# A change to a kernel

A Trainium2 kernel in raw Bass. Each change is traced through the code before it is run; then its result is given, and at the end why.

## The inputs

From the reference program:

~~~python
kernel_name = 'mk_perceiver_d2_seqx_r8_8d0760'
~~~

The reference program's inputs, by name, type and shape:

~~~text
x: float32 [32, 64, 256]
ctx_512: float32 [32, 1601, 64]
L0_xattn_Wq: float32 [256, 256]
L0_xattn_Wkv_expand: float32 [512, 64]
L0_xattn_Wout: float32 [256, 256]
L0_attn_Wq: float32 [256, 256]
L0_attn_bq: float32 [256]
L0_attn_Wk: float32 [256, 256]
L0_attn_bk: float32 [256]
L0_attn_Wv: float32 [256, 256]
L0_attn_bv: float32 [256]
L0_attn_Wo: float32 [256, 256]
L0_attn_bo: float32 [256]
L0_ffn_w1: float32 [1024, 256]
L0_ffn_w2: float32 [256, 1024]
L1_xattn_Wq: float32 [2048, 256]
L1_xattn_w_kc_q: float32 [16, 128, 192]
L1_xattn_w_kc_kv: float32 [16, 128, 64]
L1_xattn_W_qr: float32 [16, 192, 64]
L1_xattn_W_kr: float32 [16, 64, 64]
L1_xattn_Wo: float32 [256, 2048]
L1_attn_Wq: float32 [256, 256]
L1_attn_Wk: float32 [256, 256]
L1_attn_Wv: float32 [256, 256]
L1_attn_Wo: float32 [256, 256]
L1_ffn_gate_w: float32 [16, 256]
L1_ffn_sgate_w: float32 [1, 256]
L1_ffn_w13: float32 [16, 352, 256]
L1_ffn_w2: float32 [16, 256, 176]
L1_ffn_shared_gate_up_w: float32 [1408, 256]
L1_ffn_shared_down_w: float32 [256, 704]
~~~

## The kernel

This version passes the check below. Parts that the changes do not touch are left out, as marked.

~~~python
import math
from contextlib import ExitStack
import numpy as np
import concourse.bass as bass
from concourse import mybir
F32 = mybir.dt.float32
F32R = mybir.dt.float32r
BF16 = mybir.dt.bfloat16
ALU = mybir.AluOpType
ACT = mybir.ActivationFunctionType
AX = mybir.AxisListType
P = 128
B, S, D = 32, 64, 256
NT = B * S // P
DC = D // P
H, DH = 16, 16
# ... lines 17 to 20 left out
SK = 1601
DCX = 64
# ... lines 23 to 28 left out
        self.engine, self.sem, self.base, self.n = engine, sem, 0, 0
# ... lines 30 to 39 left out
def rounds(engine, first, order, start=lambda r: None):
# ... lines 41 to 53 left out
def small_attention(nc, sb, pb, sem, kind, name, w, x_all, const, nth, steps_before):
    ident, identb, maskb, head4, onesbd = (const[k] for k in ("ident", "identb", "maskb", "head4", "onesbd"))
    G = range(SLOTS)
    before = nth * NT
# ... lines 58 to 66 left out
    prob = [sb(f"{name}_prob{g}", [P, H, S]) for g in G]
    rmax = [sb(f"{name}_rmax{g}", [P, H]) for g in G]
    probT = [sb(f"{name}_probT{g}", [P, NP, P]) for g in G]
    rden = [sb(f"{name}_rden{g}", [P, D]) for g in G]
# ... lines 71 to 74 left out
    if kind == "context":
        ctxT = [sb(f"{name}_ctxT{g}", [DCX, P]) for g in G]
# ... lines 77 to 86 left out
    s_ctx = sem("attention_ctx_tile")
# ... lines 88 to 97 left out
    s_exp = sem("attention_exp")
# ... lines 99 to 103 left out
    s_x = sem("attention_x_updated")
# ... lines 105 to 111 left out
    def is_first(r):
        return isinstance(r, int) and r == 0
    with nc.Block() as block:
        @block.gpsimd
        def _(pool):
# ... lines 117 to 120 left out
            with pool.Fori(0, ROUNDS) as r:
                for g in G:
                    if kind == "context":
                        pool.wait_ge(s_qk, LEAD + r * SLOTS)
                        pool.wait_ge(s_v, LEAD + r * SLOTS)
                        pool.tensor_copy(ctxT[g][:, :], w["ctx"][:, bass.ds((r * SLOTS + g) * P, P)])\
                            .then_inc(s_ctx, 1)
# ... lines 128 to 131 left out
                if kind == "bias":
                    for g in G:
                        x = x_all[:, bass.ds(r * SLOTS + g, 1), :]
                        pool.wait_ge(s_xn, r * SLOTS + before + g + 1)
                        pool.tensor_tensor(x, x, added[:, :].unsqueeze(1), ALU.add).then_inc(s_xb, 1)
        @block.tensor
        def _(pe):
# ... lines 139 to 146 left out
            def project(r, g):
                pe.wait_ge(s_xTc, r * SLOTS + before + g + 1)
                if kind == "context":
                    pe.wait_ge(s_ctx, r * SLOTS + before + g + 1)
# ... lines 151 to 182 left out
            def scores(r, g):
                pe.wait_ge(s_x, LEAD + r * SLOTS + before)
# ... lines 185 to 189 left out
                for c in range(DC):
                    for u in range(2):
                        rows = slice(S * u, S * u + S)
                        for b in range(2):
                            last = pe.matmul(score[g][S * b:S * b + S, u, c * D:(c + 1) * D],
                                             qT[g][rows, c, b * S:(b + 1) * S], kbd[g][rows, c, :, b * S:(b + 1) * S],
                                             start=False, stop=(c == DC - 1), skip_group_check=True)
                last.then_inc(s_sc, 1)
            def turn_probs(r, g):
                pe.wait_ge(s_exp, r * SLOTS + before + g + 1)
                for j in range(NP):
                    last = pe.transpose(score[g][:, j // 4, (j % 4) * P:(j % 4 + 1) * P],
                                        prob[g][:, 2 * j:2 * j + 2, :], ident[:, :])
# ... lines 203 to 232 left out
        def _(act):
# ... lines 234 to 240 left out
            def keep_v(r, g):
                act.wait_ge(s_v, LEAD + r * SLOTS + before + g + 1)
                if is_first(r):
# ... lines 244 to 257 left out
            def exps(r, g):
                act.wait_ge(s_shift, r * SLOTS + before + g + 1)
                act.activation(prob[g][:, :, :], prob[g][:, :, :], ACT.Exp, scale=DH ** -0.5).then_inc(s_exp, 1)
# ... lines 261 to 267 left out
        def _(dve):
            step = Steps(dve, s_dve)
            if nth == 0:
                dve.sem_inc(s_x, LEAD)
            if kind == "bias":
                dve.wait_ge(s_bo, 1)
                dve.tensor_tensor(added[:, :], front[0][:, 0:D], w["bo"][:, :], ALU.add).then_inc(s_boc, 1)
            def normalise(r, slot):
                if slot:
# ... lines 277 to 281 left out
                for g in G:
                    dve.tensor_scalar(mv[g][:, 1:2], mv[g][:, 1:2], EPS, None, ALU.add).then_inc(s_var, 1)
                for g in G:
                    dve.wait_ge(s_rstd, r * SLOTS + before + g + 1)
                    dve.tensor_scalar(xn[g][:, :], x[g], mv[g][:, 0:1], rstd[g][:, 0:1], ALU.subtract, ALU.mult)\
                        .then_inc(s_xn, 1)
            def keep_qk(r, g):
# ... lines 289 to 291 left out
                if kind == "bias":
                    dve.tensor_tensor(qk[g][:, :], front[g][:, :], w["bqk"][:, :], ALU.add).then_inc(s_qkc, 1)
                else:
# ... lines 295 to 297 left out
                    dve.tensor_tensor(t1[g][:, :], front[g][:, :], w["cos"][:, :], ALU.mult)
                    dve.tensor_tensor(t2p[:, :, 0], fp[:, :, 1], sn[:, :, 0], ALU.mult)
                    step.done(dve.tensor_tensor(t2p[:, :, 1], fp[:, :, 0], sn[:, :, 1], ALU.mult))
                    dve.tensor_tensor(qk[g][:, :], t1[g][:, :], t2[g][:, :], ALU.add).then_inc(s_qkc, 1)
            def shift(r, g):
# ... lines 303 to 305 left out
                dve.tensor_tensor(prob[g][:, :, :], sc, rmax[g][:, :].unsqueeze(2).broadcast_to([P, H, S]),
                                  ALU.subtract).then_inc(s_shift, 1)
            def scale_heads(r, g):
                dve.wait_ge(s_o, r * SLOTS + before + g + 1)
                step.done(dve.reciprocal(rden[g][:, :], score[g][:, 0, D:2 * D]))
                dve.tensor_tensor(headsT[g][:, :, :], score[g][:, 0, 0:D].rearrange("p (c t) -> p c t", c=DC),
                                  rden[g][:, :].rearrange("p (c t) -> p c t", c=DC), ALU.mult).then_inc(s_on, 1)
            def update_x(r, g):
# ... lines 314 to 317 left out
                dve.tensor_tensor(x, score[g][:, 1, 0:D].unsqueeze(1), x, ALU.add).then_inc(s_x, 1)
# ... lines 319 to 326 left out
CP = CH // 2
QW = CP * S
SKP = 1608
KQ = SKP // 4
NKT = -(-SK // P)
SKT = NKT * P
KROUNDS = 4
NSUM = NKT - 1
PIECES = 16
def context_weights(sb, prep_sb, a):
    kept = (sb("cx_wbig", [P, DC, CP, 2 * CQ]), sb("cx_mw", [P, CP, 2, 3, DCX]), sb("cx_wvo", [P, CP, D]))
    shapes = {"wq": [P, CH, D], "wkcq": [P, CH, CQ], "wqrT": [DCX, CH, 2, CQ], "wkrT": [DCX, CH, DCX],
              "wkckv": [P, CH, DCX], "woT": [P, CH, D]}
    raw = {key: prep_sb(f"cx_{key}", shape) for key, shape in shapes.items()}
    return kept, raw, [(raw[key][tuple(slice(None) for _ in shape)], a[f"cx_{key}"])
                       for key, shape in shapes.items()]
def absorb_weights(nc, sem, raw, wbig, mw, wvo):
    wq, wkcq, wqrT, wkrT, wkckv, woT = (raw[key] for key in ("wq", "wkcq", "wqrT", "wkrT", "wkckv", "woT"))
    with ExitStack() as prep:
        bank = [prep.enter_context(nc.psum_tensor(f"cx_prep{i}", [P, 512], F32)) for i in range(8)]
# ... lines 347 to 355 left out
        def rotated(pe, o, j):
            for cs in range(2):
                for e, tile, rows, cols in ((0, 0, slice(0, P), slice(0, P)), (0, 1, slice(0, 64), slice(P, CQ)),
                                            (1, 1, slice(64, P), slice(P, CQ)), (1, 2, slice(0, P), slice(0, P))):
                    at = (cs * 3 + tile) * DCX
                    last = pe.matmul(o[rows, at:at + DCX], wqrT[:, 2 * j + e, cs, cols], wkrT[:, 2 * j + e, :],
                                     start=True, stop=True)
            return last
        def values(pe, o, j):
            for e in range(2):
                last = pe.matmul(o[DCX * e:DCX * e + DCX, 0:D], wkckv[:, 2 * j + e, :], woT[:, 2 * j + e, :],
# ... lines 367 to 369 left out
        jobs += [(rotated, j, mw[:, j, :, :, :], 6 * DCX) for j in range(CP)]
# ... lines 371 to 384 left out
            @block.scalar
            def _(act):
                for n, (_, _, kept, w) in enumerate(jobs):
                    if n % 2 == 1:
                        act.wait_ge(s_made, n + 1)
                        act.copy(kept, bank[n % 8][:, 0:w]).then_inc(s_act, 1)
def context_attention(nc, sb, pb, sem, a, x_all, const, wbig, mw, wvo):
    ident = const["ident"]
    tab = sb("cx_tab", [P, 2, 3, S])
    kcos = sb("cx_kcos", [P, NKT, DCX])
    ksin = sb("cx_ksin", [P, NKT, DCX])
    ctx = sb("cx_ctx", [P, NKT, DCX])
    ctxr = sb("cx_ctxr", [P, NKT, DCX])
    kr = sb("cx_kr", [P, NKT, DCX])
    khl = sb("cx_khl", [P, NKT, 2, DCX])
    kp = [sb(f"cx_kp{i}", [P, SKT], F32R) for i in range(2)]
    k1 = [sb(f"cx_k1{i}", [P, SKP], F32R) for i in range(2)]
    k2 = [sb(f"cx_k2{i}", [P, SKP], F32R) for i in range(2)]
    kv = [sb(f"cx_kv{i}", [P, NKT, DCX]) for i in range(2)]
    q1 = [sb(f"cx_q1{i}", [P, 2, CP, S], F32R) for i in range(2)]
    q2 = [sb(f"cx_q2{i}", [P, 2, CP, S], F32R) for i in range(2)]
    qs = sb("cx_qs", [DCX, 2, CP, S])
    stats = sb("cx_stats", [P, 6])
    mv = sb("cx_mv", [P, 3])
    rstd = sb("cx_rstd", [P, 1])
# ... lines 410 to 425 stand in the diff
    st = [pb(f"cx_st{e}", [P, 512]) for e in range(2)]
    av = pb("cx_av", [P, 512])
    misc = pb("cx_misc", [P, 512])
    load(nc, sem("cx_loaded"), [(tab[:, :, :, :], a["cx_tab"]), (kcos[:, :, :], a["cx_kcos"]),
                                (ksin[:, :, :], a["cx_ksin"])])
    s_set = sem("cx_padding_set")
    s_one = sem("cx_ones_set")
    s_ctx = sem("cx_context_loaded")
    s_rope = sem("cx_context_turned")
    s_kr = sem("cx_keys_summed")
    s_kh = sem("cx_kh_kept")
    s_kl = sem("cx_kl_kept")
    s_kt = sem("cx_keys_transposed")
    s_kp = sem("cx_turned_keys_kept")
    s_kd = [sem("cx_even_keys_moved"), sem("cx_odd_keys_moved")]
    s_kv = sem("cx_kv_kept")
    s_var = sem("cx_variance")
    s_rstd = sem("cx_rstd_made")
    s_xn = sem("cx_normalised")
    s_xT = sem("cx_x_turned")
    s_xTc = sem("cx_xT_kept")
    s_big = sem("cx_big_queries")
    s_rot = sem("cx_queries_rotated")
    s_eff = sem("cx_queries_made")
    s_q1a = sem("cx_even_q1_kept")
    s_q2a = sem("cx_even_q2_kept")
    s_q1b = sem("cx_odd_q1_kept")
    s_q2b = sem("cx_odd_q2_kept")
    s_mx = sem("cx_max_scores")
    s_mr = sem("cx_max_reduced")
    s_nm = sem("cx_negated_max")
    s_row = sem("cx_max_row")
    s_rowk = sem("cx_max_row_kept")
# ... lines 459 to 465 stand in the diff
    s_hd = sem("cx_heads_scaled")
    s_out = sem("cx_out")
    s_x = sem("cx_x_updated")
    s_dve = sem("cx_dve_step")
    def nk(kt):
        return min(P, SK - kt * P)
    HEADS_AT = 2
    OUT_AT = 5
    SUM_AT = 4
    KH_AT = 6
    KL_AT = 7
    TURN_AT = 7
    QUERIES_AT = 7
    NORM_AT = 10
    NEGATE_AT = 9
    ROWS_AT = 11
    def pieces(e, kt, third):
        start, end = (9, 3 * NEGATE_AT + 3) if e else (4, 3 * QUERIES_AT)
        first = lambda k: min(max(0, -(-(k - start) * PIECES // (end - start))), PIECES)
        return range(first(3 * kt + third), first(3 * kt + third + 1))
    def slot(kt):
        return kt % RING if kt < NKT - 1 else RING
    def batches(engine, before, batch):
        before()
        batch(0, 0, 0, True, True, True)
# ... lines 491 to 496 left out
    def is_first(n):
        return isinstance(n, int) and n == 0
    with nc.Block() as block:
        @block.sync
        def _(sp):
            def fetch(n):
                sp.dma_start(ctx[:, :, :], a["cx_ctxN"][bass.ds(n, 1), :, :, :]).then_inc(s_ctx, 16)
                sp.dma_start(ctxr[:, :, :], a["cx_ctxrN"][bass.ds(n, 1), :, :, :]).then_inc(s_ctx, 16)
            def move(n, e):
                sp.wait_ge(s_kp, KROUNDS * (n + 1))
                if not isinstance(n, int) or n >= 2:
                    sp.wait_ge(s_st, (n - 1) * 2 * NKT)
                sp.dma_start(k1[e][:, :].bitcast(F32), kp[e][:, 0:SKP].bitcast(F32)).then_inc(s_kd[e], 16)
                sp.dma_start(k2[e][0:DCX, :].bitcast(F32), kp[e][0:DCX, 0:SKP].bitcast(F32)).then_inc(s_kd[e], 16)
            def before():
                fetch(0)
                sp.wait_ge(s_kr, 1)
                fetch(1)
                sp.wait_ge(s_set, 6)
                move(0, 0)
                sp.wait_ge(s_kr, 2)
                fetch(2)
            def batch(n, t, e, more, next, far):
                if next:
                    move(n + 1, 1 - e)
                if far:
                    sp.wait_ge(s_kr, n + 3)
                    fetch(n + 3)
# ... lines 525 to 547 stand in the diff
                    pool.memset(q2[i][DCX:P, :, :, :].bitcast(F32), 0.0).then_inc(s_set, 1)
                pool.wait_ge(s_set, 4)
                for i in range(2):
# ... lines 551 to 567 stand in the diff
            def turn_keys(n, r):
                if r == 0:
                    pe.wait_ge(s_kl, n + 1)
                else:
                    pe.wait_ge(s_kp, KROUNDS * n + r)
                for kt in range(4 * r, min(4 * r + 4, NKT)):
                    last = pe.transpose(misc[:, kt % 4 * P:(kt % 4 + 1) * P], khl[:, kt, :, :], ident[:, :])
                last.then_inc(s_kt, 1)
            def turn_x(t):
                pe.wait_ge(s_xn, t + 1)
                if not is_first(t):
                    pe.wait_ge(s_mr, 2 * t * PIECES)
                for c in range(DC):
                    last = pe.transpose(mx[0][:, 0, c * P:(c + 1) * P], xn[:, c * P:(c + 1) * P], ident[:, :])
                last.then_inc(s_xT, 1)
            def big(t, j):
                if j == 0:
                    pe.wait_ge(s_xTc, t + 1)
                if j >= 2:
                    pe.wait_ge(s_rot, t * CP + j - 1)
                for tile in range(3):
                    for c in range(DC):
                        last = pe.matmul(mx[j % 2][:, 0, tile * P:(tile + 1) * P],
                                         wbig[:, c, j, tile * P:(tile + 1) * P], xnT[:, c, :],
                                         start=(c == 0), stop=(c == DC - 1))
                last.then_inc(s_big, 1)
            def effective(t, j):
                pe.wait_ge(s_rot, t * CP + j + 1)
                at = (j % 4) * P
                for cs in range(2):
                    for i in range(2):
                        for e in range(2):
                            tile = (0, 2)[e] if i == 0 else 1
                            rows = slice(0, P) if i == 0 else slice(64 * e, 64 * e + 64)
                            last = pe.matmul(mx[j // 4][DCX * e:DCX * e + DCX, 1, at:at + P],
                                             mw[rows, j, cs, tile, :], turn[j % 2][rows, cs, tile, :, :],
# ... lines 604 to 610 left out
            def max_scores(t, n, e, i):
# ... lines 612 to 620 left out
                if not (is_first(n) and i < 2):
# ... lines 622 to 627 left out
            def max_rows(n, p):
                if p == 0:
                    pe.wait_ge(s_nm, n + 1)
                for i in range(4):
                    for part, (w, lo) in enumerate(((nmh, True), (nml, False))):
                        last = pe.matmul(mx[p][0:1, 0, i * P:(i + 1) * P], w[:, 4 * p + i:4 * p + i + 1], identb[:, :],
                                         start=(part == 0), stop=(part == 1))
                last.then_inc(s_row, 1)
            def scores(n, t, e, kt, p):
                keys = slice(kt * P, kt * P + nk(kt))
                g = 2 * kt + p
                if not (is_first(n) and g < 2):
                    pe.wait_ge(s_exp, n * 2 * NKT + g - 1)
                if g == 0:
                    pe.wait_ge(s_rowk, 2 * n + 2)
                    pe.wait_ge(s_kd[e], 32 * t + 32)
                pe.matmul(st[p][0:nk(kt), :], k1[e][:, keys], q1[e][:, p, :, :], start=True, stop=False)
                pe.matmul(st[p][0:nk(kt), :], k2[e][:, keys], q2[e][:, p, :, :], start=False, stop=True)\
                    .then_inc(s_st, 1)
            def values(n, e, kt):
                pe.wait_ge(s_exp, n * 2 * NKT + 2 * kt + 2)
                if kt == 0:
                    pe.wait_ge(s_kv, n + 1)
                    if not is_first(n):
                        pe.wait_ge(s_avk, n)
                for p in range(2):
                    last = pe.matmul(av[DCX * p:DCX * p + DCX, :], kv[e][0:nk(kt), kt, :],
# ... lines 655 to 665 stand in the diff
                for j in range(CP):
                    last = pe.matmul(misc[:, 0:D], heads[:, j, :, :], wvo[:, j, :],
                                     start=(j == 0), stop=(j == CP - 1))
                last.then_inc(s_out, 1)
            def before():
                pe.wait_ge(s_set, 6)
                pe.wait_ge(s_one, 1)
                for r in range(KROUNDS):
                    turn_keys(0, r)
                turn_x(0)
                for j in range(CP + 2):
                    queries(0, j)
                for i in range(PIECES):
                    max_scores(0, 0, 0, i)
                for r in range(KROUNDS):
                    turn_keys(1, r)
                max_rows(0, 0)
                max_rows(0, 1)
                scores(0, 0, 0, 0, 0)
                scores(0, 0, 0, 0, 1)
            def batch(n, t, e, more, next, far):
                for kt in range(NKT):
                    for third in range(3):
                        if third == 2:
                            values(n, e, kt)
                        elif kt + 1 < NKT:
                            scores(n, t, e, kt + 1, third)
                        elif next:
                            scores(n + 1, t + e, 1 - e, 0, third)
                        if more and e == 0 and third < 2 and 0 <= kt - QUERIES_AT <= CP // 2:
                            queries(t + 1, 2 * (kt - QUERIES_AT) + third)
                        if next:
                            for i in pieces(e, kt, third):
                                max_scores(t + e, n + 1, 1 - e, i)
                            if kt == ROWS_AT and third == 1:
                                max_rows(n + 1, 0)
                                max_rows(n + 1, 1)
                    if kt == QUERIES_AT - 1 and more and e == 0:
                        turn_x(t + 1)
                    if kt == 0 and not is_first(n):
                        denominators(n - 1)
                    if kt == OUT_AT and e == 0 and not is_first(n):
                        out(t - 1)
                    if 0 <= kt - TURN_AT < KROUNDS and more:
                        if kt == TURN_AT and not is_first(n):
                            if e == 0:
                                pe.wait_ge(s_x, t)
                            else:
                                pe.wait_ge(s_hd, n)
# ... lines 715 to 719 left out
        def _(act):
            def keep_kh(n):
                act.wait_ge(s_kr, n + 1)
                if not is_first(n):
                    act.wait_ge(s_kt, KROUNDS * n)
                act.copy(khl[:, :, 0, :].bitcast(F32R), kr[:, :, :]).then_inc(s_kh, 1)
            def keep_kv(n, e):
                act.wait_ge(s_kr, n + 1)
                if not isinstance(n, int) or n >= 2:
                    act.wait_ge(s_av, (n - 1) * NKT)
                act.copy(kv[e][:, :, :], kr[:, :, :]).then_inc(s_kv, 1)
            def keep_turned(n, t, e, r):
                act.wait_ge(s_kt, KROUNDS * n + r + 1)
                if r == 0 and (not isinstance(n, int) or n >= 2):
                    act.wait_ge(s_kd[e], 32 * t)
                w = P * (min(4 * r + 4, NKT) - 4 * r)
                act.copy(kp[e][:, 4 * r * P:4 * r * P + w], misc[:, 0:w]).then_inc(s_kp, 1)
# ... lines 737 to 739 left out
            def keep_queries(t, g):
                act.wait_ge(s_eff, t * CP + 4 * g + 4)
                if g == 0 and not is_first(t):
                    act.wait_ge(s_st, (2 * t - 1) * 2 * NKT)
                    act.wait_ge(s_q2b, t)
                for e in range(2):
                    q = mx[g][DCX * e:DCX * e + DCX, 1, :].rearrange("p (j b s) -> p j b s", b=2, s=S)
                    for up in range(2):
                        act.copy(q1[0][DCX * up:DCX * up + DCX, e, 4 * g:4 * g + 4, :], q[:, :, 0, :])
                    last = act.copy(qs[:, e, 4 * g:4 * g + 4, :], q[:, :, 1, :])
                last.then_inc(s_q1a, 1)
            def odd_queries(t):
                if not is_first(t):
                    act.wait_ge(s_st, 2 * t * 2 * NKT)
                for up in range(2):
                    last = act.copy(q1[1][DCX * up:DCX * up + DCX, :, :, :], qs[:, :, :, :])
                last.then_inc(s_q1b, 1)
            def exps(n, kt):
                rows = slice(0, nk(kt))
                for p in range(2):
                    act.wait_ge(s_st, n * 2 * NKT + 2 * kt + p + 1)
                    if p == 0 and not (is_first(n) and (kt < RING or kt == NKT - 1)):
                        if kt == NKT - 1:
                            use, m = n - 1, NKT - 1
                        elif kt < RING:
                            use, m = n - 1, NKT - 1 - RING + kt
# ... lines 766 to 773 stand in the diff
                act.copy(q2[e][DCX:DCX + 1, p, :, :], mx[p][0:1, 0, :]).then_inc(s_rowk, 1)
            def keep_summed(n):
                act.wait_ge(s_av, (n + 1) * NKT)
                if not is_first(n):
                    act.wait_ge(s_hd, n)
                act.copy(summed[:, :, :], av[:, :]).then_inc(s_avk, 1)
            def before():
                act.wait_ge(s_set, 6)
                keep_kh(0)
                keep_kv(0, 0)
                for r in range(KROUNDS):
                    keep_turned(0, 0, 0, r)
                keep_x(0)
                for g in range(2):
                    keep_queries(0, g)
                keep_kh(1)
                for r in range(KROUNDS):
                    keep_turned(1, 0, 1, r)
                keep_rows(0, 0, 0)
                keep_rows(0, 0, 1)
            def batch(n, t, e, more, next, far):
                for kt in range(NKT):
                    exps(n, kt)
                    if kt == 0 and not is_first(n):
                        keep_summed(n - 1)
                    if kt == 0 and e == 0:
                        odd_queries(t)
                    if kt in (0, 1) and more and e == 1:
                        keep_queries(t + 1, kt)
                    if kt == 1 and next:
                        keep_kv(n + 1, 1 - e)
                    if kt == KH_AT and more:
                        keep_kh(n + 2)
                    if kt == QUERIES_AT and more and e == 0:
                        keep_x(t + 1)
                    if 0 <= kt - TURN_AT - 1 < KROUNDS and more:
                        keep_turned(n + 2, t + 1, e, kt - TURN_AT - 1)
                    if kt == ROWS_AT and next:
                        keep_rows(n + 1, 1 - e, 0)
                        keep_rows(n + 1, 1 - e, 1)
            batches(act, before, batch)
            keep_summed(B - 1)
# ... lines 816 to 829 stand in the diff
                step.done(dve.bn_stats(stats[:, :], x))
                dve.memset(mv[:, 2:3], 0.0)
                step.done(dve.bn_aggr(mv[:, 0:2], stats[:, :]))
                dve.tensor_scalar(mv[:, 1:2], mv[:, 1:2], EPS, None, ALU.add).then_inc(s_var, 1)
            def normalise(t):
                x = x_all[:, bass.ds(t, 1), :]
                dve.wait_ge(s_rstd, t + 1)
                if not is_first(t):
                    dve.wait_ge(s_xT, t)
                dve.tensor_scalar(xn[:, :], x, mv[:, 0:1], rstd[:, 0:1], ALU.subtract, ALU.mult).then_inc(s_xn, 1)
            def rotate(t, j):
                dve.wait_ge(s_big, t * CP + j + 1)
                if j >= 2:
                    dve.wait_ge(s_eff, t * CP + j - 1)
                q = mx[j % 2][:, 0, 0:3 * P].rearrange("p (m b s) -> p m b s", b=2, s=S)
                for cs in range(2):
                    last = dve.tensor_tensor(turn[j % 2][:, cs, :, :, :], q,
                                             tab[:, cs, :, :].unsqueeze(2).broadcast_to([P, 3, 2, S]), ALU.mult)
                last.then_inc(s_rot, 1)
            def split(t, g):
                dve.wait_ge(s_q1a, 2 * t + g + 1)
                for e in range(2):
                    q = mx[g][DCX * e:DCX * e + DCX, 1, :].rearrange("p (j b s) -> p j b s", b=2, s=S)
                    last = dve.tensor_tensor(q2[0][0:DCX, e, 4 * g:4 * g + 4, :], q[:, :, 0, :],
                                             q1[0][0:DCX, e, 4 * g:4 * g + 4, :].bitcast(F32), ALU.subtract)
                last.then_inc(s_q2a, 1)
            def odd_queries(t):
                dve.wait_ge(s_q1b, t + 1)
                dve.tensor_tensor(q2[1][0:DCX, :, :, :], qs[:, :, :, :], q1[1][0:DCX, :, :, :].bitcast(F32),
                                  ALU.subtract).then_inc(s_q2b, 1)
            def reduce_max(n, i):
                dve.wait_ge(s_mx, n * PIECES + i + 1)
                dve.tensor_reduce(mhalf[:, i // 2, i % 2:i % 2 + 1], mx[i % 2][:, :, 0:KQ], AX.XY, ALU.max)\
                    .then_inc(s_mr, 1)
            def negate_max(n, base):
                step.start(base)
                dve.wait_ge(s_mr, (n + 1) * PIECES)
# ... lines 867 to 890 stand in the diff
                x = x_all[:, bass.ds(t, 1), :]
                dve.tensor_tensor(x, misc[:, 0:D].unsqueeze(1), x, ALU.add).then_inc(s_x, 1)
            def before():
                dve.memset(ones[:, :], 1.0)
# ... lines 895 to 909 stand in the diff
                    reduce_max(0, i)
                negate_max(0, 4)
            def batch(n, t, e, more, next, far):
# ... lines 913 to 920 stand in the diff
                            for i in pieces(e, kt, third):
                                reduce_max(n + 1, i)
                    if kt == 0 and e == 0:
                        odd_queries(t)
                    if kt in (1, 2) and more and e == 1:
                        split(t + 1, kt - 1)
                    if kt in (HEADS_AT, HEADS_AT + 1) and not is_first(n):
# ... lines 928 to 937 stand in the diff
                        negate_max(n + 1, base + 2 * e)
                    if kt == NORM_AT and far and e == 1:
                        gather(t + 2, base + 4)
                    if kt == NORM_AT + 2 and far and e == 1:
                        normalise(t + 2)
            batches(dve, before, batch)
            invert(B - 1, 0)
            invert(B - 1, 1)
            scale_heads(B - 1, 1)
            update_x(NT - 1)
def context_layout(inp, a, rows, spread):
    f = np.float32
    a["cx_wq"] = inp["L1_xattn_Wq"].reshape(CH, CK, D).transpose(1, 0, 2)
    odd = np.concatenate([np.arange(P, CQ), np.arange(P)])
    wkcq = inp["L1_xattn_w_kc_q"].transpose(1, 0, 2)
    a["cx_wkcq"] = np.stack([wkcq[:, 0::2], wkcq[:, 1::2][:, :, odd]], axis=2).reshape(CK, CH, CQ)
    wqr = inp["L1_xattn_W_qr"]
    a["cx_wqrT"] = np.stack([wqr, np.roll(wqr, HALF, axis=1)], axis=1).transpose(3, 0, 1, 2)
    a["cx_wkrT"] = inp["L1_xattn_W_kr"].transpose(2, 0, 1)
    a["cx_wkckv"] = inp["L1_xattn_w_kc_kv"].transpose(1, 0, 2)
    a["cx_woT"] = inp["L1_xattn_Wo"].reshape(D, CH, CK).transpose(2, 1, 0)
    def angles(n, dim):
        inv = f(1.0) / f(10000.0) ** (np.arange(0, dim, 2, dtype=f) / f(dim))
        g = np.arange(n, dtype=f)[:, None] * inv[None, :].astype(f)
        return np.repeat(np.cos(g), 2, axis=1).astype(f), np.repeat(np.sin(g), 2, axis=1).astype(f)
# ... lines 963 to 967 left out
    cos, sin = angles(SK, DCX)
    sin = sin * np.where(np.arange(DCX) < DCX // 2, -1.0, 1.0).astype(f)
    at = np.minimum(np.arange(SKT), SK - 1)
    def tiles(m):
        return np.moveaxis(m[..., at, :].reshape(m.shape[:-2] + (NKT, P, DCX)), -2, -3)
    a["cx_kcos"], a["cx_ksin"] = tiles(cos), tiles(sin)
    a["cx_ctxN"] = tiles(inp["ctx_512"])
    a["cx_ctxrN"] = tiles(np.roll(inp["ctx_512"], DCX // 2, axis=2))
def quantise_rows(dve, step, rows, q_out, amax, inv, back, tmp, signal):
    step.each(lambda g: dve.tensor_reduce(amax[g], rows[g], AX.X, ALU.max, apply_absolute_value=True))
    step.each(lambda g: dve.tensor_scalar(amax[g], amax[g], 1e-5, None, ALU.max))
    for g in range(SLOTS):
        dve.tensor_scalar(back[g], amax[g], 1.0 / 127.0, None, ALU.mult)
    step.each(lambda g: dve.reciprocal(inv[g], amax[g]))
    step.each(lambda g: dve.tensor_scalar(inv[g], inv[g], 127.0, None, ALU.mult))
    step.each(lambda g: dve.tensor_scalar(tmp[g], rows[g], inv[g], ROUND, ALU.mult, ALU.add))
    step.each(lambda g: dve.tensor_scalar(tmp[g], tmp[g], ROUND, 127.0, ALU.subtract, ALU.min))
    for g in range(SLOTS):
        dve.tensor_scalar(q_out[g], tmp[g], -128.0, None, ALU.max).then_inc(signal, 1)
def quantised_mlp(nc, sb, pb, sem, a, x_all, const, sem_later, later):
# ... lines 988 to 996 left out
    with ExitStack() as prep:
# ... lines 998 to 1008 left out
        ones = psb("f0_ones", [P, P])
# ... lines 1010 to 1017 left out
        with nc.Block() as block:
            @block.vector
            def _(dve):
                step = Steps(dve, s_step)
                dve.memset(ones[:, :], 1.0)
                dve.tensor_copy(identb[:, :], ident[:, :])
                for w, q, lo, n, width in ((w1, q1, 0, FC, D), (w2, q2, FC, DC, FF)):
                    sc, rc = asum[:, lo:lo + n], rec[:, lo:lo + n]
                    step.done(dve.tensor_reduce(sc, w[:, :, :], AX.X, ALU.add, apply_absolute_value=True))
                    step.done(dve.tensor_scalar(sc, sc, 1.0 / width, 1e-5, ALU.mult, ALU.max))
                    step.done(dve.reciprocal(rc, sc))
                    step.done(dve.tensor_tensor(w[:, :, :], w[:, :, :], rc.unsqueeze(2).broadcast_to([P, n, width]),
                                                ALU.mult))
                    step.done(dve.tensor_scalar(w[:, :, :], w[:, :, :], ROUND, ROUND, ALU.add, ALU.subtract))
                    step.done(dve.tensor_scalar(q[:, :, :], w[:, :, :], 1.0, -1.0, ALU.min, ALU.max))
                    for i in range(n):
                        last = dve.tensor_scalar(diag[:, lo + i, :], ident[:, :], asum[:, lo + i:lo + i + 1], None,
                                                 ALU.mult)
# ... lines 1036 to 1042 left out
            def _(pe):
# ... lines 1044 to 1048 left out
                for i in range(FC):
                    pe.matmul(s1ps[:, i * P:(i + 1) * P], ones[:, :], diag[:, i, :], start=True, stop=True)
                for i in range(DC):
                    last = pe.matmul(s2ps[:, i * P:(i + 1) * P], ones[:, :], diag[:, FC + i, :], start=True, stop=True)
# ... lines 1053 to 1081 left out
    s_x = sem("f0_x_updated")
    s_dve = sem("f0_dve_step")
    steps_ahead, dve_steps = 9, 16
    with nc.Block() as block:
# ... lines 1086 to 1093 left out
        def _(pe):
# ... lines 1095 to 1099 left out
            def up_product(r, g):
                pe.wait_ge(s_y1Tc, r * SLOTS + g + 1)
                if not (isinstance(r, int) and r == 0):
# ... lines 1103 to 1113 left out
            def down_product(r, g):
                pe.wait_ge(s_y2Tc, r * SLOTS + g + 1)
                if not (isinstance(r, int) and r == 0):
                    pe.wait_ge(s_x, r * SLOTS)
# ... lines 1118 to 1134 left out
        def _(dve):
            step = Steps(dve, s_dve)
            def normalise(r, slot):
                if slot:
# ... lines 1139 to 1143 left out
                for g in G:
                    dve.tensor_scalar(mv[g][:, 1:2], mv[g][:, 1:2], EPS, None, ALU.add).then_inc(s_var, 1)
                dve.wait_ge(s_rstd, r * SLOTS + SLOTS)
                step.each(lambda g: dve.tensor_scalar(xn[g][:, :], x[g], mv[g][:, 0:1], rstd[g][:, 0:1],
                                                      ALU.subtract, ALU.mult))
# ... lines 1149 to 1151 left out
            def hidden(r, g):
                dve.wait_ge(s_up, r * SLOTS + g + 1)
                dve.scalar_tensor_tensor(out=hid[g][:, :], in0=up[g][:, :], scalar=back[g][:, 0:1], in1=s1row[:, :],
                                         op0=ALU.mult, op1=ALU.mult).then_inc(s_hid, 1)
            def quantise_hidden(r, slot):
                if slot:
# ... lines 1158 to 1162 left out
            def update_x(r, g):
# ... lines 1164 to 1166 left out
                step.each(lambda g: dve.scalar_tensor_tensor(
                    out=tmp[g][:, 0:D], in0=front[g][:, 0:D], scalar=back[g][:, 1:2], in1=s2row[:, :],
                    op0=ALU.mult, op1=ALU.mult))
                for g in G:
                    x = x_all[:, bass.ds(r * SLOTS + g, 1), :]
                    dve.tensor_tensor(x, tmp[g][:, 0:D].unsqueeze(1), x, ALU.add).then_inc(s_x, 1)
# ... lines 1173 to 1183 left out
    before = sb("moe_before", [P, E, E])
# ... lines 1185 to 1188 left out
def experts_mlp(nc, sb, pb, sem, x_all, const, wgu, wd, wr, before):
# ... lines 1190 to 1204 left out
    RING = 3
    silu = [sb(f"moe_silu{i}", [P, FE]) for i in range(RING)]
    hid = sb("moe_hid", [P, NF])
    hidT = [sb(f"moe_hidT{i}", [P, 4, P]) for i in range(2)]
    gu = [pb(f"moe_gu{i}", [P, 512]) for i in range(RING)]
    turned = [pb(f"moe_turned{i}", [P, 4, P]) for i in range(2)]
    front = pb("moe_front", [P, 512])
    acc = pb("moe_acc", [P, 512])
# ... lines 1213 to 1229 left out
    s_acc = sem("moe_down")
    s_x = sem("moe_x_updated")
# ... lines 1232 to 1239 left out
    with nc.Block() as block:
# ... lines 1241 to 1252 left out
        def _(pe):
# ... lines 1254 to 1265 left out
            def gate_up(t, g, e):
                if e >= RING:
                    pe.wait_ge(s_hid, LEAD + t * NE + e - RING + 1)
                else:
                    pe.wait_ge(s_hid, LEAD + t * NE)
                i = e % RING
# ... lines 1272 to 1285 left out
            def down(t, q):
                pe.wait_ge(s_turnc, LEAD + t * NQ + q + 1)
                if q == 0:
                    pe.wait_ge(s_x, LEAD + t)
                for k in range(4 * q, 4 * q + 4):
                    n = min(P, NF - k * P)
                    last = pe.matmul(acc[:, 0:D], hidT[q % 2][0:n, k % 4, :], wd[0:n, k, :],
                                     start=(k == 0), stop=(k == NFC - 1))
                if q == NQ - 1:
                    last.then_inc(s_acc, 1)
# ... lines 1296 to 1313 left out
        def _(act):
# ... lines 1315 to 1323 left out
            def silus(t, e):
                act.wait_ge(s_gu, t * NE + e + 1)
                act.activation(silu[e % RING][:, :], gu[e % RING][:, 0:FE], ACT.Silu).then_inc(s_silu, 1)
# ... lines 1327 to 1348 left out
        def _(dve):
            step = Steps(dve, s_dve)
            dve.sem_inc(s_hid, LEAD)
            dve.sem_inc(s_x, LEAD)
            def normalise(t, g):
# ... lines 1354 to 1357 left out
                dve.tensor_scalar(mv[g][:, 1:2], mv[g][:, 1:2], EPS, None, ALU.add).then_inc(s_var, 1)
                dve.wait_ge(s_rstd, t + 1)
                dve.tensor_scalar(xn[g][:, :], x, mv[g][:, 0:1], rstd[g][:, 0:1], ALU.subtract, ALU.mult)\
# ... lines 1361 to 1365 left out
            def coefficients(t, g):
                dve.wait_ge(s_rx, t + 1)
                dve.tensor_scalar(rw[g][:, E:E + 1], rw[g][:, E:E + 1], 1.0, None, ALU.add)
                step.done(dve.reciprocal(rsum[g][:, :], rsum[g][:, :]))
                dve.reciprocal(coef[g][:, E:E + 1], rw[g][:, E:E + 1])
                step.done(dve.tensor_scalar(rw[g][:, 0:E], rw[g][:, 0:E], rsum[g][:, 0:1], None, ALU.mult))
# ... lines 1372 to 1375 left out
                step.done(dve.tensor_tensor(equal[g][:, :, :], equal[g][:, :, :], before[:, :, :], ALU.mult))
                step.done(dve.tensor_tensor(ahead[g][:, :, :], ahead[g][:, :, :], equal[g][:, :, :], ALU.add))
                step.done(dve.tensor_reduce(rank[g][:, :], ahead[g][:, :, :], AX.X, ALU.add))
                dve.scalar_tensor_tensor(out=coef[g][:, 0:E], in0=rank[g][:, :], scalar=float(TOPK), in1=rw[g][:, 0:E],
                                         op0=ALU.is_lt, op1=ALU.mult).then_inc(s_cf, 1)
            def hidden(t, g, e):
# ... lines 1382 to 1386 left out
                dve.scalar_tensor_tensor(out=hid[:, e * FE:(e + 1) * FE], in0=silu[e % RING][:, :],
                                         scalar=coef[g][:, k:k + 1], in1=gu[e % RING][:, FE:2 * FE],
                                         op0=ALU.mult, op1=ALU.mult).then_inc(s_hid, 1)
            def update_x(t):
                dve.wait_ge(s_acc, t + 1)
                x = x_all[:, bass.ds(t, 1), :]
                dve.tensor_tensor(x, acc[:, 0:D].unsqueeze(1), x, ALU.add).then_inc(s_x, 1)
# ... lines 1394 to 1408 left out
def more_layout(inp, a, rows, spread):
    context_layout(inp, a, rows, spread)
# ... lines 1411 to 1413 left out
    a["moe_wr"] = rows(np.concatenate([inp["L1_ffn_gate_w"], inp["L1_ffn_sgate_w"]], axis=0))
# ... lines 1415 to 1440 left out
def attention_weights(sb, a, phase, kind):
    shapes = {"o": [P, DC, D]}
    if kind == "context":
        shapes |= {"q": [P, DC, D], "k": [DCX, D], "v": [DCX, 2, P], "ctx": [DCX, B * S]}
# ... lines 1445 to 1451 left out
    return w, [(w[key][tuple(slice(None) for _ in shape)], a[f"{phase}_{key}"]) for key, shape in shapes.items()]
# ... lines 1453 to 1455 left out
        def sem(name):
            if name not in semaphores:
                semaphores[name] = whole.enter_context(nc.semaphore(name))
            return semaphores[name]
        def holder(stack):
            def sb(name, shape, dt=F32):
                return stack.enter_context(nc.sbuf_tensor(name, shape, dt))
# ... lines 1463 to 1465 left out
        sb, _ = holder(whole)
# ... lines 1467 to 1520 left out
def _layout(inp):
    f = np.float32
    def rows(m):
# ... lines 1524 to 1539 left out
    a["a0_q"] = rows(inp["L0_xattn_Wq"])
    a["a0_k"] = inp["L0_xattn_Wkv_expand"][0:D].T
    a["a0_v"] = halves(inp["L0_xattn_Wkv_expand"][D:].T)
    a["a0_ctx"] = inp["ctx_512"][:, 0:S, :].transpose(2, 0, 1).reshape(DCX, B * S)
    a["a0_o"] = rows(inp["L0_xattn_Wout"])
    for ph, src in (("a1", "L0_attn"), ("a2", "L1_attn")):
        a[f"{ph}_qk"] = np.concatenate([rows(inp[f"{src}_Wq"]), rows(inp[f"{src}_Wk"])], axis=2)
        a[f"{ph}_v"] = halves(rows(inp[f"{src}_Wv"]))
        a[f"{ph}_o"] = rows(inp[f"{src}_Wo"])
# ... lines 1549 to 1556 left out
    more_layout(inp, a, rows, spread)
# ... lines 1558 to 1569 left out
~~~

## The check

Each version is built for the chip and then run in the instruction-level simulator with its race detector on. The run must end, and the outputs must be finite and agree with the reference within bounds. A version can fail by a data race, a semaphore race, a deadlock, NaN or inf, wrong values, a read of memory that it has not written, or a refusal by the build. The simulator fills memory that was never written with NaN and refuses most reads of bytes that still belong to an earlier tile.

## Change 1, to the kernel above

~~~diff
--- before.py
+++ after.py
@@ -410,16 +410,15 @@
     xn = sb("cx_xn", [P, D])
     xnT = sb("cx_xnT", [P, DC, P])
     turn = [sb(f"cx_turn{i}", [P, 2, 3, 2, S]) for i in range(2)]
-    RING = 3
+    RING = 4
     prob = [sb(f"cx_prob{i}", [P, 2, QW]) for i in range(RING + 1)]
-    acc = [sb(f"cx_acc{e}", [P, QW]) for e in range(2)]
+    acc = sb("cx_acc", [P, 2, QW])
     ones = sb("cx_ones", [P, DCX])
     identb = sb("cx_identb", [P, P], BF16)
     mhalf = sb("cx_mhalf", [P, PIECES // 2, 2])
     nmax = sb("cx_nmax", [P, PIECES // 2])
     nmh = sb("cx_nmh", [P, PIECES // 2], BF16)
     nml = sb("cx_nml", [P, PIECES // 2], BF16)
-    rden = sb("cx_rden", [P, QW])
     summed = sb("cx_summed", [P, CP, S])
     heads = sb("cx_heads", [P, CP, 2, S])
     mx = [pb(f"cx_mx{i}", [P, 2, 512]) for i in range(2)]
@@ -459,7 +458,7 @@
     s_st = sem("cx_scores")
     s_exp = sem("cx_exp")
     s_av = sem("cx_values_added")
-    s_acc = [sem("cx_even_sum"), sem("cx_odd_sum")]
+    s_acc = sem("cx_exp_sum")
     s_sum = sem("cx_denominators")
     s_rcp = sem("cx_reciprocals")
     s_avk = sem("cx_summed_kept")
@@ -525,23 +524,32 @@
             batches(sp, before, batch)
         @block.gpsimd
         def _(pool):
-            def rotate(n):
-                pool.wait_ge(s_ctx, 32 * n + 32)
-                pool.tensor_tensor(ctx[:, :, :], ctx[:, :, :], kcos[:, :, :], ALU.mult)
-                pool.tensor_tensor(ctxr[:, :, :], ctxr[:, :, :], ksin[:, :, :], ALU.mult).then_inc(s_rope, 1)
+            def rotate(n, part):
+                if part == 0:
+                    pool.wait_ge(s_ctx, 32 * n + 32)
+                    pool.tensor_tensor(ctx[:, :, :], ctx[:, :, :], kcos[:, :, :], ALU.mult)
+                else:
+                    pool.tensor_tensor(ctxr[:, :, :], ctxr[:, :, :], ksin[:, :, :], ALU.mult).then_inc(s_rope, 1)
+            def sum_keys(n):
+                pool.wait_ge(s_rope, n + 1)
+                if not is_first(n):
+                    pool.wait_ge(s_kv, n)
+                pool.tensor_tensor(kr[:, :, :], ctx[:, :, :], ctxr[:, :, :], ALU.add).then_inc(s_kr, 1)
+            def keep_kl(n):
+                pool.wait_ge(s_kh, n + 1)
+                pool.tensor_tensor(khl[:, :, 1, :], kr[:, :, :], khl[:, :, 0, :], ALU.subtract).then_inc(s_kl, 1)
             def root(t):
                 pool.wait_ge(s_var, t + 1)
                 pool.tensor_tensor(rstd[:, :], mv[:, 1:2], const["minus_half"][:, 0:1], ALU.pow).then_inc(s_rstd, 1)
             def add(n, kt):
                 rows = slice(0, nk(kt))
-                pool.wait_ge(s_exp, n * 2 * NKT + 2 * kt + 1)
+                pool.wait_ge(s_exp, n * 2 * NKT + 2 * kt + 2)
                 if kt == 1:
                     pool.wait_ge(s_sum, n)
                 else:
-                    pool.wait_ge(s_acc[0], n * NSUM + kt - 1)
-                sofar = prob[0][rows, 0, :] if kt == 1 else acc[0][rows, :]
-                pool.tensor_tensor(acc[0][rows, :], sofar, prob[slot(kt)][rows, 0, :], ALU.add)\
-                    .then_inc(s_acc[0], 1)
+                    pool.wait_ge(s_acc, n * NSUM + kt - 1)
+                sofar = prob[0][rows, :, :] if kt == 1 else acc[rows, :, :]
+                pool.tensor_tensor(acc[rows, :, :], sofar, prob[slot(kt)][rows, :, :], ALU.add).then_inc(s_acc, 1)
             def before():
                 for i in range(2):
                     pool.memset(k2[i][DCX:P, :].bitcast(F32), 0.0).then_inc(s_set, 1)
@@ -551,17 +559,25 @@
                     pool.memset(k2[i][DCX:DCX + 1, :].bitcast(F32), 1.0).then_inc(s_set, 1)
                 pool.wait_ge(s_set, 6)
                 root(0)
-                rotate(0)
-                rotate(1)
+                for n in range(2):
+                    rotate(n, 0)
+                    rotate(n, 1)
+                    sum_keys(n)
+                    keep_kl(n)
                 root(1)
-                rotate(2)
+                rotate(2, 0)
+                rotate(2, 1)
             def batch(n, t, e, more, next, far):
                 for kt in range(1, NKT):
                     add(n, kt)
                     if kt == NORM_AT and far and e == 1:
                         root(t + 2)
-                    if kt == NORM_AT and far:
-                        rotate(n + 3)
+                    if kt in (NORM_AT - 1, NORM_AT + 1) and far:
+                        rotate(n + 3, kt // NORM_AT)
+                    if kt == SUM_AT and more:
+                        sum_keys(n + 2)
+                    if kt == KL_AT and more:
+                        keep_kl(n + 2)
             batches(pool, before, batch)
         @block.tensor
         def _(pe):
@@ -655,11 +671,10 @@
                                      prob[slot(kt)][0:nk(kt), p, :], start=(kt == 0), stop=(kt == NKT - 1))
                 last.then_inc(s_av, 1)
             def denominators(n):
-                for p in range(2):
-                    pe.wait_ge(s_acc[p], (n + 1) * NSUM)
+                pe.wait_ge(s_acc, (n + 1) * NSUM)
                 pe.wait_ge(s_rowk, min(2 * n + 4, 2 * B) if isinstance(n, int) else 2 * n + 4)
                 for p in range(2):
-                    last = pe.matmul(misc[DCX * p:DCX * p + DCX, :], ones[:, :], acc[p][:, :], start=True, stop=True)
+                    last = pe.matmul(misc[DCX * p:DCX * p + DCX, :], ones[:, :], acc[:, p, :], start=True, stop=True)
                 last.then_inc(s_sum, 1)
             def out(t):
                 pe.wait_ge(s_hd, 2 * t + 2)
@@ -766,8 +781,7 @@
                         else:
                             use, m = n, kt - RING
                         act.wait_ge(s_av, use * NKT + m + 1)
-                        for s in s_acc:
-                            act.wait_ge(s, use * NSUM + max(m, 1))
+                        act.wait_ge(s_acc, use * NSUM + max(m, 1))
                     act.activation(prob[slot(kt)][rows, p, :], st[p][rows, :], ACT.Exp).then_inc(s_exp, 1)
             def keep_rows(n, e, p):
                 act.wait_ge(s_row, 2 * n + p + 1)
@@ -816,14 +830,6 @@
         @block.vector
         def _(dve):
             step = Steps(dve, s_dve)
-            def sum_keys(n):
-                dve.wait_ge(s_rope, n + 1)
-                if not is_first(n):
-                    dve.wait_ge(s_kv, n)
-                dve.tensor_tensor(kr[:, :, :], ctx[:, :, :], ctxr[:, :, :], ALU.add).then_inc(s_kr, 1)
-            def keep_kl(n):
-                dve.wait_ge(s_kh, n + 1)
-                dve.tensor_tensor(khl[:, :, 1, :], kr[:, :, :], khl[:, :, 0, :], ALU.subtract).then_inc(s_kl, 1)
             def gather(t, base):
                 step.start(base)
                 x = x_all[:, bass.ds(t, 1), :]
@@ -867,24 +873,14 @@
                 step.done(dve.tensor_reduce(nmax[:, :], mhalf[:, :, :], AX.X, ALU.max, negate=True))
                 step.done(dve.tensor_copy(nmh[:, :], nmax[:, :]))
                 dve.tensor_tensor(nml[:, :], nmax[:, :], nmh[:, :], ALU.subtract).then_inc(s_nm, 1)
-            def add(n, kt):
-                rows = slice(0, nk(kt))
-                dve.wait_ge(s_exp, n * 2 * NKT + 2 * kt + 2)
-                if kt == 1:
-                    dve.wait_ge(s_sum, n)
-                else:
-                    dve.wait_ge(s_acc[1], n * NSUM + kt - 1)
-                sofar = prob[0][rows, 1, :] if kt == 1 else acc[1][rows, :]
-                dve.tensor_tensor(acc[1][rows, :], sofar, prob[slot(kt)][rows, 1, :], ALU.add)\
-                    .then_inc(s_acc[1], 1)
             def invert(n, half):
                 dve.wait_ge(s_sum, n + 1)
                 cols = slice(half * QW // 2, (half + 1) * QW // 2)
-                dve.reciprocal(rden[:, cols], misc[:, cols]).then_inc(s_rcp, 1)
+                dve.reciprocal(misc[:, cols], misc[:, cols]).then_inc(s_rcp, 1)
             def scale_heads(n, e):
                 dve.wait_ge(s_rcp, 2 * n + 2)
                 dve.wait_ge(s_avk, n + 1)
-                dve.tensor_tensor(heads[:, :, e, :], summed[:, :, :], rden[:, :].rearrange("p (j s) -> p j s", s=S),
+                dve.tensor_tensor(heads[:, :, e, :], summed[:, :, :], misc[:, :].rearrange("p (j s) -> p j s", s=S),
                                   ALU.mult).then_inc(s_hd, 1)
             def update_x(t):
                 dve.wait_ge(s_out, t + 1)
@@ -895,15 +891,11 @@
                 dve.tensor_copy(identb[:, :], ident[:, :]).then_inc(s_one, 1)
                 gather(0, 0)
                 normalise(0)
-                sum_keys(0)
-                keep_kl(0)
                 for j in range(CP):
                     rotate(0, j)
                     if j == 5:
                         split(0, 0)
                 split(0, 1)
-                sum_keys(1)
-                keep_kl(1)
                 gather(1, 2)
                 normalise(1)
                 for i in range(PIECES):
@@ -913,8 +905,6 @@
                 base = 6 + 6 * t - (0 if more or e else 2)
                 for kt in range(NKT):
                     for third in range(3):
-                        if third == 1 and kt:
-                            add(n, kt)
                         if third < 2 and more and e == 0 and 0 <= kt - QUERIES_AT < CP // 2:
                             rotate(t + 1, 2 * (kt - QUERIES_AT) + third)
                         if next:
@@ -928,10 +918,6 @@
                         invert(n - 1, kt - HEADS_AT)
                         if kt == HEADS_AT + 1:
                             scale_heads(n - 1, 1 - e)
-                    if kt == SUM_AT and more:
-                        sum_keys(n + 2)
-                    if kt == KL_AT and more:
-                        keep_kl(n + 2)
                     if kt == OUT_AT + 1 and e == 0 and not is_first(n):
                         update_x(t - 1)
                     if next and kt == NEGATE_AT:
~~~

### Trace

1. The diff, hunk by hunk.
- Tiles: RING 3 to 4 (five `prob` tiles); `acc` becomes one [P, 2, QW] tile; `rden` goes.
- Semaphores: the pair `s_acc` becomes one.
- Pool: `rotate` is split in two parts; `sum_keys` and `keep_kl` (kr, khl; s_kr, s_kl) arrive; `add` covers both halves.
- Pool's prologue and batch are reordered, at kt 4, 7, 9, 11.
- PE: `denominators` waits on the single `s_acc` and reads `acc[:, p, :]`.
- ACT: `exps` has one `s_acc` wait.
- DVE: loses `sum_keys`, `keep_kl`, `add`; `invert` writes its reciprocal back into PSUM `misc`; `scale_heads` reads `misc`.

2. Ring. NKT = ceil(1601/128) = 13 and NSUM = 12. `slot` gives kt % 4 for kt 0 to 11, and 4 for kt 12. For kt = 0 of a later batch, `m = NKT - 1 - RING + kt` = 8, and 8 % 4 = 0, the same slot. For kt = 3, m = 11, slot 3. For kt = 6, m = 2, slot 2. kt = 12 reuses m = 12 of batch n-1. The wait `use * NSUM + max(m, 1)` counts the add that read slot m; slot 0 is read by add 1. The s_av wait covers PE's read.

3. `add`. It waits `2 * kt + 2`, so both halves of prob[kt] and, by ACT order, prob[0] are written. At kt = 1 all 128 rows of acc are written; at kt = 12 only 65 rows are read and written. `pool.wait_ge(s_sum, n)` holds the first write until denominators(n-1) has read acc. All operands are SBUF, legal for Pool. Closed.

4. Space. One more prob tile adds 2*512*4 = 4096 bytes; acc is unchanged at 4096; rden gives back 2048. Growth is 2048 bytes per partition. Left-out allocations prevent a total.

5. Pool's moved key work. Could the prologue lock? `sum_keys(0)` gives s_kr 1, which lets SP issue fetch(1) and ACT do keep_kh(0), giving s_kh 1 for `keep_kl(0)`. `sum_keys(1)` needs s_kv 1, from ACT's second call. `keep_kl(1)` needs keep_kh(1), which follows keep_queries(0, g); those need DVE's rotates and root(0), which Pool has already done. root(1) comes after, and DVE needs it only at normalise(1). No cycle appears.

6. In a middle batch, Pool does sum_keys(n+2) after add 4. It needs s_rope n+3, from rotate(n+2, 1) at kt 11 of batch n-1, and s_kv n+2, from ACT at kt 1. keep_kl(n+2) after add 7 needs s_kh n+3, from ACT at kt 6, whose exps(6) needs only add 2. PE waits on s_kl at kt 7 after issuing scores 8. This proceeds.

7. kr is rewritten after `pool.wait_ge(s_kv, n)`; ACT's keep_kh for the old kr precedes that keep_kv, and in a middle batch keep_kl's own read is followed by PE's turn and ACT's work. The new khl half follows s_kh, and keep_kh waits `s_kt, KROUNDS * n`. Pool's read-after-write of kr is carried by s_kr, ACT, s_kh. The Trainium skill says consecutive Pool instructions are not a barrier between cores, though each core here rereads its own partitions.

8. Operands of the new `invert`. An fp32 VectorE write into PSUM is legal, and `scale_heads` has one PSUM input (misc) beside SBUF `summed`. `s_rcp, 2 * n + 2` orders its read after both halves.

9. misc now stays live until scale_heads. Who overwrites it next? In an even batch, `out(t - 1)` waits `s_hd, 2 * t + 2` with its own t. turn_keys at kt 7 waits s_x t for e = 0 or `s_hd, n` for e = 1. scale_heads(n-1) makes s_hd = n. These close.

10. The remaining writer is denominators(n), at kt 0 of batch n+1. Its removed wait was `s_acc[1]`, raised by DVE's own add, which followed invert(n-1) and scale_heads(n-1) in DVE's queue. The new `s_acc` comes from Pool. For a middle n, `s_rowk, 2 * n + 4` comes from keep_rows(n+1), which needs max_rows(n+1), which needs s_nm from negate_max(n+1) at kt 9 of batch n. That is after scale_heads(n-1) at kt 3 on DVE. Ordered.

11. Last trip, n = B-1 = 31. The row wait is `min(2 * n + 4, 2 * B)` = min(66, 64) = 64. Count 64 comes from keep_rows(31), fed by negate_max(31) in batch 30. DVE's invert(30) and scale_heads(30) run in batch 31, at kt 2 and 3, after that point. So s_rowk orders nothing here.

12. Does Pool's s_acc = 32*12 = 384 carry DVE? In batch 31 Pool's add waits on s_exp, s_sum 31 and s_acc; with more and far false there is no root or key work. ACT's exps wait on s_st, s_av, s_acc. keep_summed(30) at kt 0 waits `s_hd, 30`, which is scale_heads(29). PE's values wait on s_exp, s_kv, s_avk 31. With more and next false PE does no max_scores, max_rows or turn_keys, and `out` in a batch needs e = 0 while batch 31 has e = 1. No edge leads from DVE's batch-31 work to PE before denominators(31).

13. The wait that names scale_heads(30) is in ACT's keep_summed(31), `act.wait_ge(s_hd, n)` = 31, which raises s_avk; `denominators` does not wait on s_avk. `out(15)` waits s_hd 32. DVE reaches invert(31) only after s_sum 32, so denominators(31) must run before `out(15)`. PE's lines 715 to 719, including its closing calls, are left out, so the exact call is unseen; the printed body of denominators has no DVE wait.

14. Thus PE's matmul into all of `misc` for n = 31 and DVE's `reciprocal(misc, misc)` and read of misc for n = 30 touch the same bank and partitions with nothing between. In time DVE is probably long finished, so values would likely come out right, but that is timing and not an order. The Trainium skill says engines synchronise only through semaphores and that TensorE and VectorE in one bank and quadrant collide.

15. Weighing. Ring, sums, key work and waits trace through without a deadlock or an unwritten read. The fault is the ordering lost with DVE's `add`: only the final denominators lacks the s_rowk cover. A race detector should report PE's write against DVE's access of misc at the end of the context attention. The remaining doubt is an unseen wait in the left-out closing lines of PE.

Verdict before the run: it fails with a data race (chance of passing: 12 in 100).

### Result

The version failed with a data race.

~~~text
PsumBankConflict: PSUM bank conflict (core 0): PE WRITE(cx_misc) and the earlier DVE READ(cx_misc) both use PSUM bank 7, partitions 0-31, and nothing orders them: the earlier instruction is DVE instruction #1877 and engine PE is only synchronized with DVE instructions through #1874.
Prior Instruction I-6103 : DVE TensorTensor wait:S[cx_summed_kept]>=31 out=[dt.float32@cx_heads_set:[[1024, 128], [128, 8], [1, 64]]] in=[dt.float32@cx_summed_set:[[512, 128], [1, 512]], dt.float32@cx_misc_set:[[512, 128], [1, 512]]] op=AluOpType.mult  update:S[cx_heads_scaled]++1
Current Instruction I-4580 :  PE Matmult wait:S[cx_max_row_kept]>=64 out=[dt.float32@cx_misc_set:[[512, 64], [1, 512]]] in=[dt.float32@cx_acc_set:[[1024, 128], [1, 512]], dt.float32@cx_ones_set:[[64, 128], [1, 64]]] start_tensor_calc=True stop_tensor_calc=True tile_size=(128, 64) tile_position=(0, 0) 
~~~

## Trying a fix

Steps 11 to 14 found this fault: the PE Matmult waiting `cx_max_row_kept` >= 64 is denominators(31), and DVE #1877, waiting `cx_summed_kept` >= 31, is scale_heads(30). PE knows DVE only through #1874. `denominators` itself must wait for `s_hd` to reach n.

~~~diff
--- before.py
+++ after.py
@@ -673,4 +673,6 @@
             def denominators(n):
                 pe.wait_ge(s_acc, (n + 1) * NSUM)
+                if not is_first(n):
+                    pe.wait_ge(s_hd, n)
                 pe.wait_ge(s_rowk, min(2 * n + 4, 2 * B) if isinstance(n, int) else 2 * n + 4)
                 for p in range(2):
~~~

Count n of `s_hd` is scale_heads(n-1), the last reader of misc, and both inverts precede it. The next increment needs `s_sum` n+1, hence comes after this wait. No cycle appears: scale_heads(n-1) needs denominators(n-1) and keep_summed(n-1), both issued earlier in batch n. No space is added. Only a fault hidden behind this late one, in out(15) or the closing lines, remains as a risk, and a small one. Chance of passing: 92 in 100.

The patched version passed the check.

The run confirms that the `s_hd` wait cures the fault; the patched version was not run on a chip. For n = 1 to 30 `s_rowk` already gives this order, so the new wait adds order only on the last trip. No part of the change is given up. `pe.wait_ge(s_avk, n + 1)` in `denominators` would likely serve too.

"the last reader of misc" holds only on the last trip: in batch n, `update_x(t - 1)` (for even n above 0) and ACT's `keep_turned` (where `more` holds) read it later. `s_rowk` orders those reads before `denominators(n)`.

## Why change 1 failed

PE and DVE must have an order on one PSUM bank and quadrant, whatever the time between them. The message says that nothing orders the two here, and the Trainium skill on PSUM gives the rule to guard PSUM with semaphores by bank and quadrant.

Before the change, two things protected these lines. `scale_heads` read `rden`, so of the two only `invert` read `misc`. And `s_acc[1]` was raised by DVE's own `add`, which followed that work in DVE's queue.

By that page an overlap on a chip would raise an error and spoil data; no run shows whether the two overlap there.

The trace in hindsight. Steps 10 to 12 decided it: the lost `s_acc[1]`, the cap at 64, and no other path from DVE's batch 31 to PE. Step 14 names the pair reported; its `reciprocal` accesses are likely unordered too, but the message names only the TensorTensor.

Step 6 is false in "needs only add 2": `exps` at kt 6 also waits on `s_st` and on `s_av` for m = 2. The conclusion stands, since PE's values and scores for those tiles need no later Pool work.

Step 13 left a doubt over PE's left-out closing lines. The result settles it: no wait there orders the pair. The deadlock and key-work checks agree with the patched version, which passed and keeps those lines.

To carry over. When an accumulation moves from one engine to another, or a PSUM tile stays live longer, list which work of the old engine its semaphore implicitly ordered. Then test the remaining waits on the last trip, where a capped count such as `min(2 * n + 4, 2 * B)` may cover less.
